# A change to a kernel

A Trainium2 kernel in raw Bass. Each change is traced through the code before it is run; then its result is given, and at the end why.

## The inputs

From the reference program:

~~~python
kernel_name = 'mk_recurrent_d1_jaxref_r4_e008f3'
_drawn_inputs = setup_inputs
def setup_inputs(seed: int=0):
    np.random.seed(seed)
    _w = jnp.asarray
    def _L0_attn_setup():
        import jax, jax.numpy as jnp
        import numpy as np
        D_MODEL = 256
        N_STATE = 256
        def _ssm_scan(A, B_x):
            a = jnp.broadcast_to(A, B_x.shape)
            def combine(c1, c2):
                a1, b1 = c1
                a2, b2 = c2
                return (a1 * a2, a2 * b1 + b2)
            _, h = jax.lax.associative_scan(combine, (a, B_x), axis=1)
            return h
        key = jax.random.key(seed)
        k_x, k_A, k_Bw, k_Bb, k_Cw, k_Cb = jax.random.split(key, 6)
        x = jax.random.normal(k_x, (8, 512, D_MODEL), dtype=jnp.float32)
        log_A = jax.random.normal(k_A, (N_STATE,), dtype=jnp.float32) * 0.1 - 1.0
        bnd_B = 1.0 / np.sqrt(D_MODEL)
        B_w = jax.random.uniform(k_Bw, (N_STATE, D_MODEL), minval=-bnd_B, maxval=bnd_B, dtype=jnp.float32)
        B_b = jax.random.uniform(k_Bb, (N_STATE,), minval=-bnd_B, maxval=bnd_B, dtype=jnp.float32)
        bnd_C = 1.0 / np.sqrt(N_STATE)
        C_w = jax.random.uniform(k_Cw, (D_MODEL, N_STATE), minval=-bnd_C, maxval=bnd_C, dtype=jnp.float32)
        C_b = jax.random.uniform(k_Cb, (D_MODEL,), minval=-bnd_C, maxval=bnd_C, dtype=jnp.float32)
        return {'x': x, 'log_A': log_A, 'B_w': B_w, 'B_b': B_b, 'C_w': C_w, 'C_b': C_b}
    _L0_attn_in = _L0_attn_setup()
    def _L0_ffn_setup():
        import jax, jax.numpy as jnp
        import numpy as np
        B, S, H, I, E, TOP_K = (1, 512, 256, 512, 8, 2)
        key = jax.random.key(seed)
        ks = jax.random.split(key, 6)
        x = jax.random.normal(ks[0], (B, S, H), dtype=jnp.float32)
        Wr = jax.random.normal(ks[1], (H, E), dtype=jnp.float32) * (1.0 / np.sqrt(H))
        br = jnp.zeros((E,), dtype=jnp.float32)
        W1 = jax.random.normal(ks[2], (E, H, I), dtype=jnp.float32) * (1.0 / np.sqrt(H))
        W3 = jax.random.normal(ks[3], (E, H, I), dtype=jnp.float32) * (1.0 / np.sqrt(H))
        W2 = jax.random.normal(ks[4], (E, I, H), dtype=jnp.float32) * (1.0 / np.sqrt(I))
        return {'x': x, 'Wr': Wr, 'br': br, 'W1': W1, 'W3': W3, 'W2': W2}
    _L0_ffn_in = _L0_ffn_setup()
    _d = {'L0_attn_x': _L0_attn_in['x'], 'L0_attn_log_A': _L0_attn_in['log_A'], 'L0_attn_B_w': _L0_attn_in['B_w'], 'L0_attn_B_b': _L0_attn_in['B_b'], 'L0_attn_C_w': _L0_attn_in['C_w'], 'L0_attn_C_b': _L0_attn_in['C_b'], 'L0_ffn_Wr': _L0_ffn_in['Wr'], 'L0_ffn_br': _L0_ffn_in['br'], 'L0_ffn_W1': _L0_ffn_in['W1'], 'L0_ffn_W3': _L0_ffn_in['W3'], 'L0_ffn_W2': _L0_ffn_in['W2']}
    _x0 = _d['L0_attn_x']
    _d['L0_attn_x'] = jax.random.normal(jax.random.fold_in(jax.random.key(seed), 1), (8, 1024, 256), dtype=_x0.dtype)
    del _x0
    return _d
def setup_inputs(seed=0):
    import zlib
    import numpy as np
    out = dict(_drawn_inputs(seed))
    spreads = {'L0_ffn_br': (0.0, 0.293)}
    factors = {'L0_attn_log_A': 64.0, 'L0_attn_B_b': 8.0, 'L0_attn_C_b': 6.491}
    for name, (base, spread) in spreads.items():
        noise = np.random.default_rng([zlib.crc32(name.encode()), seed]).standard_normal(out[name].shape)
        drawn = base * np.exp(spread * noise) if base else spread * noise
        out[name] = jnp.asarray(drawn.astype(out[name].dtype))
    for name, factor in factors.items():
        out[name] = (out[name] * factor).astype(out[name].dtype)
    return out
~~~

## The kernel

This version passes the check below. Parts that the changes do not touch are left out, as marked.

~~~python
from contextlib import ExitStack, contextmanager
import concourse.bass as bass
from concourse import mybir
P = 128
BATCH, SEQ, D = 8, 1024, 256
E, I = 8, 512
N_STATE = 256
EPS = 1e-5
T = BATCH * SEQ
TILES = T // P
CT = 4
CHUNKS = TILES // CT
CW = CT * P
KD = D // P
ROW = D + 2
KI = I // P
KN = N_STATE // P
TW = 2 * P
EXP_TILES = 2 * T // TW + E - 1
SLOT_TILES = EXP_TILES * TW // P
SLOTS = SLOT_TILES * P
PAIRS = 2 * TILES
W_COLS = 2 * KD * I + KI * D
W3_AT, W2_AT = KD * I, 2 * KD * I
W_PARTS = ((0, KD * I), (W3_AT, KD * I), (W2_AT, KI * D))
LO_AT = W2_AT
LN_GROUPS = ((0, 2), (2, 4), (4, 8), (8, 12), (12, 14), (14, 16))
LN_GROUP = [n for n, (a, b) in enumerate(LN_GROUPS) for c in range(a, b)]
XN_HOME = CHUNKS - 2
# ... lines 30 to 42 stand in the diff
        yield n * step + start
def build(nc, x, log_A, B_w, B_b, C_w, C_b, Wr, br, W1, W3, W2, out):
    f32, f32r, bf16, i32 = mybir.dt.float32, mybir.dt.float32r, mybir.dt.bfloat16, mybir.dt.int32
    ALU, ACT, AX = mybir.AluOpType, mybir.ActivationFunctionType, mybir.AxisListType
    x_v = x.rearrange("b (j p) d -> p (b j) d", p=P)
    out_v = out.rearrange("b (j p) d -> p (b j) d", p=P)
    xn_rows = nc.dram_tensor("xn_rows", [T + TW, ROW], f32).ap()
    xn_v = xn_rows[0:T, 0:D].rearrange("(j p) d -> p j d", p=P)
    weights_v = xn_rows[0:T, D:ROW].rearrange("(j p) k -> p j k", p=P)
    y_rows = nc.dram_tensor("y_rows", [T + TW, D], f32).ap()
    y_v = y_rows[0:T, :].rearrange("(j p) d -> p j d", p=P)
    ctx = ExitStack()
    with ctx:
        def sb(name, shape, dt, where=ctx):
            return where.enter_context(nc.sbuf_tensor(name, shape, dt))
        def sem(name):
            return ctx.enter_context(nc.semaphore(name))
        x_sb = sb("x_sb", [P, TILES, D], f32)
        h_sb = sb("h_sb", [P, BATCH * KN * SEQ], f32)
        ident = sb("ident", [P, P], f32)
        token_idx = sb("token_idx", [P, SLOT_TILES], i32)
        choice_of = sb("choice_of", [P, SLOT_TILES], f32)
        new_expert = sb("new_expert", [P, EXP_TILES], i32)
        weights = sb("weights", [P, TILES, 2], f32)
        A_sb = sb("A_sb", [P, KN], f32)
        Bb_sb = sb("Bb_sb", [P, KN], f32)
        with ExitStack() as head:
            xnT = sb("xnT", [P, CHUNKS, KD, CW], f32, head)
            scratch = sb("scratch", [P, 2 * CT * D], f32, head)
            BwT = sb("BwT", [P, KD, N_STATE], f32, head)
            Wr_sb = sb("Wr_sb", [P, KD, E], f32, head)
            Wr_q = sb("Wr_q", [P, KD, Q], f32, head)
            stats = sb("stats", [P, 4, CT, 6], f32, head)
            meanvar = sb("meanvar", [P, CHUNKS, CT, 2], f32, head)
            rstd = sb("rstd", [P, CHUNKS, CT], f32, head)
# ... lines 78 to 86 stand in the diff
            xg = sb("xg", [P, XG_RING, 2, ROW], f32, mid)
            xh = sb("xh", [P, KD * TW], f32r, mid)
            xl = sb("xl", [P, KD * TW], f32r, mid)
            hbuf = sb("hbuf", [P, KI * TW], f32, mid)
            hh = sb("hh", [P, 2, KI * TW], f32r, mid)
            hl = sb("hl", [P, 2, KI * TW], f32r, mid)
            y_sb = sb("y_sb", [P, Y_RING, 2, D], f32, mid)
            y_low = sb("y_low", [P, 2, D], f32, mid)
            w_slot = sb("w_slot", [P, SLOT_TILES], f32, mid)
        with ExitStack() as tail:
            Cw_raw = sb("Cw_raw", [P, KD, N_STATE], f32, tail)
            Cb_raw = sb("Cb_raw", [P, D], f32, tail)
            CwT = sb("CwT", [P, KN * D], f32, tail)
            Cb_rows = sb("Cb_rows", [P, 2 * D], f32r, tail)
            Cb_hi = sb("Cb_hi", [P, D], f32r, tail)
            pick = sb("pick", [P, P], f32r, tail)
            pad_to_weights = sb("pad_to_weights", [P, W_COLS - 2 * KN * D - 4 * D - P], f32, tail)
            yy = sb("yy", [P, CHUNKS, CT * D], f32, tail)
        del pad_to_weights
# ... lines 106 to 112 stand in the diff
            at = cursor[0]
            cursor[0] += cols
            assert cursor[0] <= BATCH * KN * SEQ
            v = h_sb[:, at:at + cols]
            return v if dt == f32 else v.bitcast(dt)
        Bw_raw = xnT[:, CHUNKS - 1, 0, :].rearrange("p (k d) -> p k d", k=KN)
# ... lines 119 to 141 stand in the diff
        bank = [ctx.enter_context(nc.psum_tensor(f"bank{n}", [P, 512], f32)) for n in range(8)]
        ps_logitsT, ps_logits = bank[6], (bank[4], bank[5], bank[7], bank[6])
        ps_rank, ps_count = bank[5], bank[6]
        ps_edges, ps_hist, ps_cum, ps_val = bank[7], bank[5], bank[6], bank[7]
        ps_gate, ps_up, ps_xT, ps_y = (bank[0], bank[1]), (bank[2], bank[3]), bank[4], (bank[5], bank[7])
        x_loaded = [sem(f"x_loaded{c}") for c in range(CHUNKS)]
        small_loaded = sem("small_loaded")
        bw_loaded = sem("bw_loaded")
        xn_stored = [sem(f"xn_stored{b}") for b in range(BATCH)]
        consts_ready = sem("consts_ready")
        pool_step = sem("pool_step")
        A_ready = sem("A_ready")
        BwT_psum, BwT_ready = sem("BwT_psum"), sem("BwT_ready")
        stats_ready, meanvar_ready, root_ready, rstd_ready = sem("stats_ready"), sem("meanvar_ready"), sem("root_ready"), sem("rstd_ready")
        xn_dve_ready, xn_pool_ready, xn_act_ready = sem("xn_dve_ready"), sem("xn_pool_ready"), sem("xn_act_ready")
        xnT_psum, xnT_ready, router_done = sem("xnT_psum"), sem("xnT_ready"), sem("router_done")
        Wr_ready, logitsT_ready, logits_psum = sem("Wr_ready"), sem("logitsT_ready"), sem("logits_psum")
# ... lines 159 to 168 stand in the diff
        raw_loaded = [sem(f"raw_loaded{n}") for n in (1, 3, 2)]
        w_high = [sem(f"w_high{n}") for n in (1, 3, 2)]
        w_low = [sem(f"w_low{n}") for n in (1, 3, 2)]
        xg_loaded = [sem(f"xg_loaded{q}") for q in range(XG_RING)]
        xT_psum, xh_ready, xl_ready = sem("xT_psum"), sem("xh_ready"), sem("xl_ready")
        gate_psum, up_psum, silu_ready, h_ready = sem("gate_psum"), sem("up_psum"), sem("silu_ready"), sem("h_ready")
        hh_ready, hl_ready = sem("hh_ready"), sem("hl_ready")
        tile_done, y_low_ready, y_ready = sem("tile_done"), sem("y_low_ready"), sem("y_ready")
        slot_weighed = sem("slot_weighed")
        y_stored = [sem(f"y_stored{q}") for q in range(Y_RING)]
        scan_done = sem("scan_done")
        c_loaded, rows_cleared, CwT_psum = sem("c_loaded"), sem("rows_cleared"), sem("CwT_psum")
        CwT_ready, Cb_hi_ready, Cb_ready = sem("CwT_ready"), sem("Cb_hi_ready"), sem("Cb_ready")
        y_loaded = [sem(f"y_loaded{c}") for c in range(CHUNKS)]
        s_psum = sem("s_psum")
        g_ready, u_ready, out_ready = sem("g_ready"), sem("u_ready"), sem("out_ready")
        out_stored = sem("out_stored")
        def h_half(g0, q):
            return h_sb[:, bass.ds(g0 * SEQ, KN * SEQ)].rearrange("p (m s) -> p m s", m=KN)[:, :, q * CW:(q + 1) * CW]
        def wait_apart(eng, semaphore, value):
            eng.wait_ge(semaphore, value)
            eng.sem_inc(waits_passed, 1)
        def w_part(n, low):
            at, cols = W_PARTS[n]
            if n == 2:
                return W_sb[:, 2 * at:2 * (at + cols)].rearrange("p (k s d) -> p k s d", k=KI, s=2)[:, :, low, :]
            return W_sb[:, low * LO_AT + at:low * LO_AT + at + cols]
        def raw_part(n):
            at, cols = W_PARTS[n]
# ... lines 198 to 200 left out
        def _(eng):
# ... lines 202 to 207 left out
            for c in range(CHUNKS):
                wait_xn(c)
                eng.dma_start(xn_v[:, c * CT:(c + 1) * CT, :], xn_of(c)).then_inc(xn_stored[c // 2], 16)
            W_v = (W1.rearrange("e (k p) i -> p e k i", p=P), W3.rearrange("e (k p) i -> p e k i", p=P),
                   W2.rearrange("e (k p) d -> p e k d", p=P))
            def zero_rows():
                eng.wait_ge(zeros_ready, 1)
                for n in range(ZERO_PARTS):
                    j = TILES // ZERO_PARTS
                    eng.dma_start(y_v[:, n * j:(n + 1) * j, :], zeros[:, 0:D].unsqueeze(1).broadcast_to([P, j, D])).then_inc(rows_zeroed, 16)
                for rows in (xn_rows, y_rows):
# ... lines 219 to 233 stand in the diff
            for row in CB_ROWS:
                eng.dma_start(Cb_raw[row:row + 1, :], C_b.rearrange("(a n) -> a n", a=1)).then_inc(c_loaded, 16)
            eng.wait_ge(tile_done, EXP_TILES)
            for q in range(Y_RING):
                eng.wait_ge(y_stored[q], 32 * len(range(q, EXP_TILES, Y_RING)))
# ... lines 239 to 243 left out
            for n in range(2):
                at = (CHUNKS - 1) * CT + n * CT // 2
                eng.wait_ge(out_ready, 2 * CHUNKS - 1 + n)
                eng.dma_start(out_v[:, at:at + CT // 2, :], x_sb[:, at:at + CT // 2, :]).then_inc(out_stored, 16)
            eng.wait_ge(out_stored, 16 * (CHUNKS + 1))
        @block.gpsimd
        def _(eng):
            done = [0]
            def link(ins):
                done[0] += 1
                ins.then_inc(pool_step, 1)
                eng.wait_ge(pool_step, done[0])
            for m in (ident, before):
                eng.memset(m[:, :], 0.0 if m is ident else 1.0).then_inc(pool_step, 1)
            eng.memset(ones, 1.0)
# ... lines 259 to 268 stand in the diff
            eng.affine_select(out=ident[:, :], in_=ident[:, :], compare_op=ALU.not_equal, fill=1.0, base=0,
                              pattern=[[-1, P]], channel_multiplier=1)
            eng.affine_select(out=before, in_=before, compare_op=ALU.is_gt, fill=0.0, base=0,
                              pattern=[[1, P]], channel_multiplier=-1).then_inc(consts_ready, 1)
            for c in range(CHUNKS):
                wait_apart(eng, rstd_ready, LN_GROUP[c] + 1)
                for t in POOL_TILES:
# ... lines 276 to 282 stand in the diff
            tile_no = iota_f[:, 0:EXP_TILES]
            link(eng.tensor_scalar(pool_t, tile_no, starts[:, 1:2], None, ALU.is_equal))
            for e in range(2, E):
                link(eng.tensor_scalar(pool_u, tile_no, starts[:, e:e + 1], float(e), ALU.is_equal, ALU.mult))
# ... lines 287 to 293 stand in the diff
                                           in_offset=bass.IndirectOffsetOnAxis(ap=token_idx[:, 2 * i + t:2 * i + t + 1], axis=0))\
                       .then_inc(xg_loaded[i % XG_RING], 16)
            def scatter(i):
                wait_apart(eng, y_ready, i + 1)
                if i:
                    eng.wait_ge(y_stored[(i - 1) % Y_RING], 32 * ((i - 1) // Y_RING + 1))
                for t in range(2):
                    eng.indirect_dma_start(out=y_rows,
                                           out_offset=bass.IndirectOffsetOnAxis(ap=token_idx[:, 2 * i + t:2 * i + t + 1], axis=0),
                                           in_=y_sb[:, i % Y_RING, t, :], in_offset=None, bounds_check=T + TW - 1, oob_is_err=True,
                                           compute_op=ALU.add)\
                       .then_inc(y_stored[i % Y_RING], 16)
            eng.wait_ge(tables_ready, 1)
# ... lines 307 to 313 stand in the diff
            for i in range(EXP_TILES):
                if i + XG_RING < EXP_TILES:
                    wait_apart(eng, slot_weighed, i + 1)
                    gather(i + XG_RING)
                scatter(i)
        @block.scalar
        def _(eng):
# ... lines 321 to 324 left out
            eng.dma_start(br_sb[:, :], br.rearrange("(a e) -> a e", a=1).broadcast_to([P, E])).then_inc(small_loaded, 16)
            def keep_xnT(c):
                eng.wait_ge(xnT_psum, c + 1)
                for k in range(KD):
                    last = eng.activation(xnT[:, c, k, :], bank[c % 2 * 2 + k][:, :], ACT.Copy)
                last.then_inc(xnT_ready, 1)
            def keep_logits(g):
# ... lines 332 to 334 left out
                eng.activation(logitsT[:, g % 2 * CW:(g % 2 + 1) * CW], ps_logitsT[:, :], ACT.Copy).then_inc(logitsT_ready, 1)
            def take_root(n):
                a, b = LN_GROUPS[n]
                eng.wait_ge(meanvar_ready, n + 1)
                eng.activation(root[:, a * CT:b * CT].rearrange("p (c t) -> p c t", t=CT), meanvar[:, a:b, :, 1], ACT.Sqrt,
                               bias=eps_sb[:, :]).then_inc(root_ready, 1)
            def scale_xn(c):
                eng.wait_ge(rstd_ready, LN_GROUP[c] + 1)
                for t in ACT_TILES:
                    last = eng.activation(xn_of(c)[:, t, :], x_sb[:, c * CT + t, :], ACT.Identity,
                                          scale=rstd[:, c, t:t + 1], bias=shift[:, c, t:t + 1])
# ... lines 346 to 349 left out
            eng.activation(BwT[:, :, :], bank[5][:, :].rearrange("p (k n) -> p k n", k=KD), ACT.Copy).then_inc(BwT_ready, 1)
            eng.wait_ge(small_loaded, 64)
            eng.activation(Wr_q[:, :, 0:E], Wr_sb[:, :, :], ACT.Copy).then_inc(Wr_ready, 1)
# ... lines 353 to 357 left out
                    take_root(LN_GROUP[c + 1])
                if c >= 7 and c % 4 == 3:
                    keep_logits(c // 4 - 1)
            keep_xnT(CHUNKS - 1)
# ... lines 362 to 368 stand in the diff
            for c in range(BX_BEFORE):
                if c == 2:
                    eng.wait_ge(top2_ready, 1)
                    eng.activation(weights[:, :, 1], m2, ACT.Exp).then_inc(ratio_ready, 1)
                if c == 3:
                    eng.activation(A_sb[:, :], A_sb[:, :], ACT.Sigmoid).then_inc(A_ready, 1)
                    eng.wait_ge(weights_ready, 1)
# ... lines 376 to 403 stand in the diff
                return eng.value_load(new_expert[0:1, bass.ds(i, 1)], min_val=0, max_val=E - 1)
            def high_if(e, n):
# ... lines 406 to 423 stand in the diff
            def silu(i, n):
                if not isinstance(i, int) or i:
                    eng.wait_ge(hl_ready, 2 * i + (n - 1))
                eng.wait_ge(gate_psum, 2 * i + (n + 1))
# ... lines 428 to 431 left out
            def keep_y_low(i):
                eng.wait_ge(slot_weighed, i + 1)
                for t in range(2):
                    eng.activation(y_low[:, t, :], ps_y[t][:, D:2 * D], ACT.Identity, scale=w_slot[:, bass.ds(2 * i + t, 1)]).then_inc(y_low_ready, 1)
# ... lines 436 to 475 left out
            eng.wait_ge(tile_done, EXP_TILES)
# ... lines 477 to 481 left out
        def _(eng):
            done = [0]
            def link(ins, between=lambda: None):
                done[0] += 1
                ins.then_inc(dve_step, 1)
                between()
                eng.wait_ge(dve_step, done[0])
# ... lines 489 to 498 left out
            def invert_root(n, a, b, between):
                mean, var = meanvar[:, a:b, :, 0], meanvar[:, a:b, :, 1]
                r0, t0, t1 = (v[:, at + a * CT:at + b * CT].rearrange("p (c t) -> p c t", t=CT)
# ... lines 502 to 508 left out
                eng.scalar_tensor_tensor(out=shift[:, a:b, :], in0=mean, scalar=-1.0, in1=r, op0=ALU.mult, op1=ALU.mult).then_inc(rstd_ready, 1)
# ... lines 510 to 528 left out
            def tiles(v):
# ... lines 530 to 535 left out
            eng.wait_ge(xn_stored[BATCH - 1], 32)
# ... lines 537 to 553 left out
            eng.tensor_tensor(m2, m2, m1, ALU.subtract).then_inc(top2_ready, 1)
# ... lines 555 to 559 left out
            eng.tensor_tensor(w2, w2, w1, ALU.subtract).then_inc(weights_ready, 1)
# ... lines 561 to 572 left out
            link(eng.tensor_scalar(base, starts, float(TW), None, ALU.mult))
            eng.tensor_tensor(T3, T3, per_expert(base), ALU.add)
            link(eng.tensor_tensor(T0, T0, per_expert(base), ALU.add))
            eng.tensor_tensor(T1, T1, T3, ALU.mult).then_inc(slots_ready, 1)
            link(eng.tensor_tensor(T2, T2, T3, ALU.mult))
            by_choice = slot.rearrange("p (j k) -> p j k", k=2)
            eng.tensor_reduce(by_choice[:, :, 0], T1, AX.X, ALU.add)
            link(eng.tensor_reduce(by_choice[:, :, 1], T2, AX.X, ALU.add))
            def halves(value, value_i, part, lo, hi):
                link(eng.tensor_copy(value_i, value))
                link(eng.tensor_single_scalar(part, value_i, P - 1, ALU.bitwise_and))
                link(eng.tensor_copy(lo, part))
                link(eng.tensor_single_scalar(part, value_i, 7, ALU.logical_shift_right))
                link(eng.tensor_copy(hi, part))
            halves(slot, slot_i, part_i, slot_lo, slot_hi)
# ... lines 588 to 629 stand in the diff
                return eng.value_load(new_expert[0:1, bass.ds(i, 1)], min_val=0, max_val=E - 1)
            def low_if(e, n):
                with eng.If(e > 0):
                    eng.wait_ge(w_high[n], e + 1)
                    low(n)
            def x_low(i, q):
                eng.wait_ge(xh_ready, i + 1)
                eng.tensor_tensor(xl[:, :], ps_xT[:, :], xh[:, :].bitcast(f32), ALU.subtract).then_inc(xl_ready, 1)
                for t in range(2):
                    at = bass.ds(2 * i + t, 1)
                    last = eng.scalar_tensor_tensor(out=w_slot[:, at], in0=xg[:, q, t, D + 1:D + 2], scalar=choice_of[:, at],
                                                    in1=xg[:, q, t, D:D + 1], op0=ALU.mult, op1=ALU.add)
                last.then_inc(slot_weighed, 1)
            def mul_up(i, n):
# ... lines 644 to 646 left out
                eng.tensor_tensor(half, half, ps_up[n][:, :], ALU.mult).then_inc(h_ready, 1)
            def h_low(i, r, n):
                cols = slice(n * 512, (n + 1) * 512)
                eng.wait_ge(hh_ready, 2 * i + (n + 1))
                eng.tensor_tensor(hl[:, r, cols], hbuf[:, cols], hh[:, r, cols].bitcast(f32), ALU.subtract).then_inc(hl_ready, 1)
# ... lines 652 to 659 left out
            def expert_step(i, n, stored=None, w2=True, gate=True, xT=True):
# ... lines 661 to 672 left out
                if xT:
                    x_low(i + 2, (n + 2) % XG_RING)
                h_low(i + 1, 1 - r, 0)
                if xT:
                    low_if(e_next, 1)
                h_low(i + 1, 1 - r, 1)
            for n in range(2):
                eng.wait_ge(w_high[n], 1)
                low(n)
            x_low(0, 0)
            eng.wait_ge(w_high[2], 1)
            low(2)
            expert_step(-1, 3, w2=False)
            eng.wait_ge(A_ready, 1)
            eng.wait_ge(bx_ready, 2 * CHUNKS)
            def step_and_scan(i0, n, **how):
                expert_step(i0 + n, n, **how)
                h_b = h_sb[:, bass.ds(i0 * (KN * SEQ // 4), KN * SEQ)]
                at = n * CW
                if n % 2:
                    eng.wait_ge(scan_done, i0 + n)
                eng.tensor_tensor_scan(h_b[:, at:at + CW], A_sb[:, n // 2:n // 2 + 1].broadcast_to([P, CW]),
                                       h_b[:, at:at + CW], h_b[:, at - 1:at] if n % 2 else 0.0,
                                       ALU.mult, ALU.add).then_inc(scan_done, 1)
# ... lines 697 to 710 left out
            eng.wait_ge(dve_step, done[0])
# ... lines 712 to 718 left out
            for n in range(2):
                eng.tensor_tensor(Cb_rows[low, n * D:(n + 1) * D], Cb_raw[low, :], Cb_hi[low, :].bitcast(f32), ALU.subtract).then_inc(Cb_ready, 1)
            def apply(c):
                eng.wait_ge(g_ready, c + 1)
                for n, b in enumerate(S_BANKS[c % len(S_BANKS)]):
                    two = yy[:, c, n * 512:(n + 1) * 512]
                    eng.wait_ge(s_psum, 2 * c + n + 1)
                    eng.tensor_tensor(two, two, bank[b][:, :], ALU.mult).then_inc(u_ready, 1)
            def add_x(c, n):
                eng.wait_ge(u_ready, 2 * c + n + 1)
                x_g = x_sb[:, c * CT + n * CT // 2:c * CT + (n + 1) * CT // 2, :].rearrange("p t d -> p (t d)")
                eng.tensor_tensor(x_g, yy[:, c, n * 512:(n + 1) * 512], x_g, ALU.add).then_inc(out_ready, 1)
# ... lines 731 to 738 left out
        def _(eng):
# ... lines 740 to 764 left out
            def transpose_logits(g):
                eng.wait_ge(logitsT_ready, g + 1)
                for t in range(CT):
                    at = g % 2 * CW + t * P
# ... lines 769 to 782 left out
            def make_bx(c, q, reused, between=lambda n: None):
                for m in range(KN):
                    if reused:
                        eng.wait_ge(bx_ready, 2 * c + m - 3)
                    for k in range(KD):
                        last = eng.matmul(bank[2 * q + m][:, :], BwT[:, k, m * P:(m + 1) * P],
                                          xnT[:, bass.ds(c, 1), k, :].rearrange("p a c -> p (a c)"), start=k == 0, stop=k == KD - 1)
                        if k < KD - 1:
                            between(m * KD + k)
                    last.then_inc(bx_psum, 1)
                    between(m * KD + KD - 1)
            for c in range(3):
                make_bx(c, c % 2, c >= 2)
            eng.wait_ge(top2_ready, 1)
            eng.matmul(ps_rank[:, :], before, tab[3], start=True, stop=True)
            eng.matmul(ps_count[:, :], ones, tab[3], start=True, stop=True).then_inc(rank_psum, 1)
            for c in range(3, 5):
                make_bx(c, c % 2, True)
            eng.wait_ge(slots_ready, 1)
# ... lines 802 to 834 stand in the diff
                    for t in range(2):
                        last = eng.transpose(ps_xT[:, k * TW + t * P:k * TW + (t + 1) * P], xg[:, r, t, k * P:(k + 1) * P], ident[:, :])
                last.then_inc(xT_psum, 1)
            def product(o, w_at, done):
                for m in range(KI):
                    part = o[m // 2][:, m % 2 * TW:(m % 2 + 1) * TW]
                    for k in range(KD):
                        at = w_at + k * I + m * P
                        high, low = W_sb[:, at:at + P], W_sb[:, LO_AT + at:LO_AT + at + P]
# ... lines 844 to 846 left out
                        last = eng.matmul(part, high, x_l, start=False, stop=k == KD - 1)
                    if m % 2:
                        last.then_inc(done, 1)
# ... lines 850 to 859 left out
            def down(i, r, first=False, last=False):
                if last:
                    eng.wait_ge(hl_ready, 2 * i + 2)
                    eng.wait_ge(w_low[2], E)
# ... lines 864 to 867 left out
                for t in range(2):
                    for k in range(KI):
                        at = 2 * (W2_AT + k * D)
# ... lines 871 to 901 left out
            eng.wait_ge(scan_done, 4 * BATCH)
# ... lines 903 to 916 left out
            for c in range(CHUNKS):
                if c == 2:
                    eng.wait_ge(y_ready, EXP_TILES)
# ... lines 920 to 935 left out
~~~

## The check

Each version is built for the chip and then run in the instruction-level simulator with its race detector on. The run must end, and the outputs must be finite and agree with the reference within bounds. A version can fail by a data race, a semaphore race, a deadlock, NaN or inf, wrong values, a read of memory that it has not written, or a refusal by the build. The simulator fills memory that was never written with NaN and refuses most reads of bytes that still belong to an earlier tile. The race detector takes semaphore waits and drains, with what follows from them, as order. Queue order serves between TensorE's matmuls and transposes, except in the row-tile case below; on another engine it does not order a compute instruction's write after an earlier compute instruction's read, whatever the distance. It also counts as data races, when nothing orders them, two engines on one PSUM bank and 32-partition quadrant, reads included; two matmuls from different row tiles of one tiling mode into one bank and quadrant; and two Pool instructions in which different Q7 cores both read or both write the same 16 partitions, the cores being counted from each operand's start partition. A wait on an engine's compute instruction covers its earlier compute instructions. Most reads of SBUF or PSUM bytes last written under another tensor's name are refused, padding included.

## Change 1, to the kernel above

~~~diff
--- before.py
+++ after.py
@@ -30,13 +30,13 @@
 DVE_TILES, POOL_TILES, ACT_TILES = (0,), (1,), (2, 3)
 Q = 32
 LOWEST = -3.0e38
-XG_RING, Y_RING, OH_RING = 4, 2, 8
+XG_RING, Y_RING, OH_RING = 4, 2, 3
 CB_ROWS = (0, 32)
 S_BANKS = ((0, 1), (2, 3), (4, 6), (5, 7))
-BX_BEFORE = 8
 ZERO_PARTS = 4
-BX_PAIRS = PAIRS // (CHUNKS - BX_BEFORE)
-ACT_PAIRS = (5, 13)
+BX_BEFORE, BX_AFTER = 7, 12
+BATCH_TILES = 4
+BATCHES = TILES // BATCH_TILES
 @contextmanager
 def loop(eng, start, end, step):
     with eng.Fori(0, (end - start) // step) as n:
@@ -78,9 +78,7 @@
             shift = sb("shift", [P, CHUNKS, CT], f32, head)
             br_sb = sb("br_sb", [P, E], f32, head)
             eps_sb = sb("eps_sb", [P, 1], f32, head)
-            distance = sb("distance", [P, 2, SLOT_TILES], bf16, head)
-            minus_val = sb("minus_val", [P, 1], f32, head)
-            zero_bf = sb("zero_bf", [P, SLOT_TILES], bf16, head)
+            zero_bf = sb("zero_bf", [P, 2 * SLOT_TILES], bf16, head)
         with ExitStack() as mid:
             raw = sb("raw", [P, W_COLS], f32, mid)
             W_sb = sb("W_sb", [P, 2 * W_COLS], f32r, mid)
@@ -106,7 +104,7 @@
         def xn_of(c):
             part = h_sb[:, c * CT * D:(c + 1) * CT * D] if c < XN_HOME else scratch[:, (c - XN_HOME) * CT * D:(c - XN_HOME + 1) * CT * D]
             return part.rearrange("p (t d) -> p t d", t=CT)
-        zeros = xnT[:, 3, 0, 0:ROW]
+        zeros = xnT[:, 2, 0, 0:ROW]
         tab = [scratch[:, n * 512:(n + 1) * 512] for n in range(4)]
         cursor = [(BATCH - 1) * KN * SEQ]
         def late(cols, dt=f32):
@@ -119,23 +117,31 @@
         root, newton = xnT[:, CHUNKS - 1, 1, 0:TILES], xnT[:, CHUNKS - 1, 1, TILES:3 * TILES]
         before = late(P)
         ones = late(P)
-        iota_bf = late(SLOT_TILES // 2, bf16)
+        iota_two = late(SLOT_TILES, bf16)
         iota_f = late(SLOT_TILES)
-        token_val = late(2)
+        token_val = late(1)
         rank_desc = late(E)
         slot = tab[3][:, 2 * SLOT_TILES:2 * SLOT_TILES + PAIRS]
-        slot_lo, slot_hi = late(PAIRS), late(PAIRS)
+        slot_lo, slot_hi = late(PAIRS // 2, bf16), late(PAIRS // 2, bf16)
         m1, m2 = late(TILES), late(TILES)
         key = tab[3][:, 512 - TILES:512]
         total, tiles_of, ends, starts, base = late(E), late(E), late(E), late(E), late(E)
         total_i = late(E, i32)
-        edge, edge_lo, edge_hi = late(4), late(4), late(4)
+        edge, edge_lo, edge_hi = late(4), late(2, bf16), late(2, bf16)
         edge_i, edge_part = late(4, i32), late(4, i32)
-        logitsT = h_sb[:, cursor[0]:cursor[0] + 2 * CW]
-        L_ring = late(OH_RING * P // 2, bf16).rearrange("p (r c) -> p r c", r=OH_RING)
-        R_ring = late(OH_RING * SLOT_TILES // 2, bf16).rearrange("p (r c) -> p r c", r=OH_RING)
+        logitsT = late(2 * CW)
+        def one_hot_places(flat, tiles, cols):
+            return flat[:, 0:tiles * 2 * cols].rearrange("p (n c k) -> p n c k", n=tiles, k=2)
+        edge_L = one_hot_places(logitsT[:, 0:CW].bitcast(bf16), 2, P)
+        edge_R = one_hot_places(logitsT[:, CW:2 * CW].bitcast(bf16), 2, SLOT_TILES) if 2 * SLOT_TILES <= CW else None
+        rings = xnT[:, 3:BX_BEFORE, :, :].rearrange("p c k n -> p (c k n)").bitcast(bf16)
+        L_cols, R_cols = 2 * BATCH_TILES * P, 2 * BATCH_TILES * SLOT_TILES
+        L_ring = [one_hot_places(rings[:, r * L_cols:(r + 1) * L_cols], BATCH_TILES, P) for r in range(OH_RING)]
+        R_ring = [one_hot_places(rings[:, OH_RING * L_cols + r * R_cols:OH_RING * L_cols + (r + 1) * R_cols], BATCH_TILES, SLOT_TILES)
+                  for r in range(OH_RING)]
         wide = [tab[1 + n // 3][:, (n % 3) * SLOT_TILES:(n % 3 + 1) * SLOT_TILES] for n in range(8)]
-        hist, cum, val, t0, t1, t2 = wide[0], wide[1], wide[2], wide[3], wide[4], wide[5]
+        hist, cum, val, t0, token_step = wide[0], wide[1], wide[2], wide[3], wide[4]
+        trash = hist
         t0_i, t1_i = wide[6].bitcast(i32), wide[7].bitcast(i32)
         slot_i, part_i = t0_i[:, 0:PAIRS], t1_i[:, 0:PAIRS]
         pool_u, pool_t, pool_v = (tab[0][:, n * SLOT_TILES:n * SLOT_TILES + EXP_TILES] for n in range(3))
@@ -159,10 +165,9 @@
         dve_step, waits_passed = sem("dve_step"), sem("waits_passed")
         top2_ready, rank_psum, slots_ready = sem("top2_ready"), sem("rank_psum"), sem("slots_ready")
         ratio_ready, weights_ready, w_stored = sem("ratio_ready"), sem("weights_ready"), sem("w_stored")
-        zeros_ready, rows_zeroed, trash_ready = sem("zeros_ready"), sem("rows_zeroed"), sem("trash_ready")
+        zeros_ready, rows_zeroed, token_step_ready = sem("zeros_ready"), sem("rows_zeroed"), sem("token_step_ready")
         edges_psum, edges_ready = sem("edges_psum"), sem("edges_ready")
-        hist_psum, hist_ready, cum_psum, cum_used = sem("hist_psum"), sem("hist_ready"), sem("cum_psum"), sem("cum_used")
-        onehot_act_ready, near_ready = sem("onehot_act_ready"), sem("near_ready")
+        hist_psum, hist_ready, cum_psum, cum_ready = sem("hist_psum"), sem("hist_ready"), sem("cum_psum"), sem("cum_ready")
         onehot_ready, onehot_used, table_psum, tables_ready = sem("onehot_ready"), sem("onehot_used"), sem("table_psum"), sem("tables_ready")
         tiles_ready = sem("tiles_ready")
         bx_psum, bx_ready = sem("bx_psum"), sem("bx_ready")
@@ -219,15 +224,16 @@
                     cols = rows.shape[1]
                     eng.dma_start(rows[T:T + TW, :].rearrange("(t p) d -> p t d", p=P),
                                   zeros[:, 0:cols].unsqueeze(1).broadcast_to([P, 2, cols])).then_inc(rows_zeroed, 16)
-            eng.wait_ge(bx_psum, 2 * 3)
+            eng.wait_ge(bx_psum, 2 * 2)
             for e in range(E):
                 for n, (at, cols) in enumerate(W_PARTS):
                     if e:
                         eng.wait_ge(w_low[n], e)
+                    elif n == 2:
+                        zero_rows()
+                        eng.wait_ge(rows_zeroed, 16 * (ZERO_PARTS + 2))
                     k = W_v[n].shape[2]
                     eng.dma_start(raw[:, at:at + cols].rearrange("p (k i) -> p k i", k=k), W_v[n][:, e, :, :]).then_inc(raw_loaded[n], 16)
-                if e == 0:
-                    zero_rows()
             for n in range(3):
                 eng.wait_ge(w_low[n], E)
             eng.dma_start(Cw_raw[:, :, :], C_w.rearrange("(k p) n -> p k n", p=P)).then_inc(c_loaded, 16)
@@ -259,10 +265,9 @@
             eng.memset(eps_sb[:, :], EPS)
             eng.memset(zero_bf[:, :], 0.0)
             eng.memset(Wr_q[:, :, :], 0.0)
-            eng.iota(iota_bf, [[1, SLOT_TILES]], base=0, channel_multiplier=0, allow_small_or_imprecise_dtypes=True)
+            eng.iota(iota_two, [[1, SLOT_TILES], [0, 2]], base=0, channel_multiplier=0, allow_small_or_imprecise_dtypes=True)
             eng.iota(iota_f, [[1, SLOT_TILES]], base=0, channel_multiplier=0, allow_small_or_imprecise_dtypes=True)
-            eng.iota(token_val, [[P, 2]], base=1, channel_multiplier=1, allow_small_or_imprecise_dtypes=True)
-            eng.iota(minus_val[:, :], [[0, 1]], base=-1 - P, channel_multiplier=-1, allow_small_or_imprecise_dtypes=True)
+            eng.iota(token_val, [[0, 1]], base=1, channel_multiplier=1, allow_small_or_imprecise_dtypes=True)
             eng.iota(rank_desc, [[-1, E]], base=E, channel_multiplier=0, allow_small_or_imprecise_dtypes=True)
             done[0] += 2
             eng.wait_ge(pool_step, done[0])
@@ -276,7 +281,7 @@
                     last = eng.tensor_scalar(xn_of(c)[:, t, :], x_sb[:, c * CT + t, :], meanvar[:, c, t, 0:1], rstd[:, c, t:t + 1],
                                              ALU.subtract, ALU.mult)
                 last.then_inc(xn_pool_ready, 1)
-            eng.wait_ge(bx_psum, 2 * 4)
+            eng.wait_ge(bx_psum, 2 * 3)
             eng.memset(zeros, 0.0).then_inc(zeros_ready, 1)
             eng.wait_ge(slots_ready, 1)
             eng.wait_ge(edges_psum, 1)
@@ -287,7 +292,10 @@
                 link(eng.tensor_tensor(pool_t, pool_t, pool_u, ALU.add))
             eng.tensor_copy(new_expert[:, :], pool_t).then_inc(tiles_ready, 1)
             eng.wait_ge(cum_psum, 1)
-            eng.iota(hist, [[0, EXP_TILES], [P, 2]], base=T, channel_multiplier=1, allow_small_or_imprecise_dtypes=True).then_inc(trash_ready, 1)
+            link(eng.iota(trash, [[0, EXP_TILES], [P, 2]], base=T, channel_multiplier=1, allow_small_or_imprecise_dtypes=True))
+            wait_apart(eng, cum_ready, 1)
+            link(eng.tensor_scalar(token_step, cum, float(P), -1.0, ALU.mult, ALU.add))
+            eng.tensor_tensor(token_step, token_step, trash, ALU.subtract).then_inc(token_step_ready, 1)
             def gather(i):
                 for t in range(2):
                     eng.indirect_dma_start(out=xg[:, i % XG_RING, t, :], out_offset=None, in_=xn_rows,
@@ -307,7 +315,7 @@
             for b in range(BATCH):
                 eng.wait_ge(xn_stored[b], 32)
             eng.wait_ge(rows_zeroed, 16 * (ZERO_PARTS + 2))
-            eng.wait_ge(bx_psum, 2 * CHUNKS)
+            eng.wait_ge(bx_psum, 2 * BX_AFTER)
             eng.wait_ge(w_stored, 16)
             for i in range(XG_RING):
                 gather(i)
@@ -362,7 +370,7 @@
             keep_logits(CHUNKS // 4 - 1)
             def keep_bx(c0, q, m):
                 eng.wait_ge(bx_psum, 2 * (c0 + q) + m + 1)
-                if isinstance(c0, int) and q == m == 0 and c0 < XN_HOME:
+                if q == m == 0 and c0 < XN_HOME:
                     eng.wait_ge(xn_stored[c0 // 2], 32)
                 eng.activation(h_half(c0, q)[:, m, :], bank[2 * q + m][:, :], ACT.Identity,
                                bias=Bb_sb[:, m:m + 1]).then_inc(bx_ready, 1)
@@ -376,28 +384,9 @@
                     eng.dma_start(weights_v, weights[:, :, :], allow_slow_non_contiguous=True).then_inc(w_stored, 16)
                 for m in range(KN):
                     keep_bx(c // 2 * 2, c % 2, m)
-            def one_hots(s, k):
-                r, n = ACT_PAIRS[k] % OH_RING, s * BX_PAIRS + ACT_PAIRS[k]
-                eng.wait_ge(onehot_used, n + 1)
-                for v, value in ((0, slot_lo), (1, slot_hi)):
-                    last = eng.activation(distance[:, v, :], iota_bf, ACT.Abs, bias=value[:, bass.ds(n, 1)], scale=-1.0)
-                last.then_inc(near_ready, 1)
-                eng.wait_ge(near_ready, s * len(ACT_PAIRS) + k + 1)
-                eng.activation(L_ring[:, r, :], distance[:, 0, 0:P], ACT.Relu, bias=token_val[:, 1:2], scale=minus_val[:, :])
-                eng.activation(R_ring[:, r, :], distance[:, 1, :], ACT.Relu, bias=ones[:, 0:1], scale=-1.0).then_inc(onehot_act_ready, 1)
-            def one_hots_and_bx(c0, q, keep=True):
+            for c in range(BX_BEFORE, BX_AFTER):
                 for m in range(KN):
-                    for k, at in enumerate(ACT_PAIRS):
-                        if at * KN // BX_PAIRS == m:
-                            one_hots(c0 + (q - BX_BEFORE), k)
-                    if keep:
-                        keep_bx(c0, q, m)
-            for b in range(BX_BEFORE // 2, BATCH):
-                eng.wait_ge(xn_stored[b], 32)
-            eng.wait_ge(hist_ready, 1)
-            with loop(eng, BX_BEFORE, CHUNKS - 2, 2) as c0:
-                for q in range(2):
-                    one_hots_and_bx(c0, q)
+                    keep_bx(c // 2 * 2, c % 2, m)
             def high(n):
                 eng.activation(w_part(n, 0), raw_part(n), ACT.Copy).then_inc(w_high[n], 1)
             def next_expert(i):
@@ -406,18 +395,16 @@
                 with eng.If(e > 0):
                     eng.wait_ge(raw_loaded[n], e * 16 + 16)
                     high(n)
-            for q in range(2):
-                one_hots_and_bx(CHUNKS - 2, q, keep=False)
-            eng.wait_ge(bx_psum, 2 * 9)
-            eng.wait_ge(rows_zeroed, 16 * (ZERO_PARTS + 2))
+            eng.wait_ge(table_psum, 1)
             for n in range(3):
                 eng.wait_ge(raw_loaded[n], 16)
                 high(n)
-            eng.wait_ge(tables_ready, 1)
-            eng.wait_ge(tiles_ready, 1)
-            for q in range(2):
+            for c in range(BX_AFTER, CHUNKS):
+                if c == CHUNKS - 2:
+                    eng.wait_ge(tables_ready, 1)
+                    eng.wait_ge(tiles_ready, 1)
                 for m in range(KN):
-                    keep_bx(CHUNKS - 2, q, m)
+                    keep_bx(c // 2 * 2, c % 2, m)
             def x_high(i):
                 eng.wait_ge(xT_psum, i + 1)
                 eng.activation(xh[:, :], ps_xT[:, :], ACT.Copy).then_inc(xh_ready, 1)
@@ -588,42 +575,39 @@
             eng.wait_ge(edges_psum, 1)
             link(eng.tensor_copy(edge, ps_edges[:, :].rearrange("p (g c) -> p g c", g=4)[:, :, 0]))
             halves(edge, edge_i, edge_part, edge_lo, edge_hi)
-            def one_hots(r, lo, hi, v, sem_ready):
-                if v is None:
-                    eng.tensor_scalar(L_ring[:, r, :], iota_bf[:, 0:P], lo, None, ALU.is_equal)
-                else:
-                    eng.tensor_scalar(L_ring[:, r, :], iota_bf[:, 0:P], lo, v, ALU.is_equal, ALU.mult)
-                eng.tensor_scalar(R_ring[:, r, :], iota_bf, hi, None, ALU.is_equal).then_inc(sem_ready, 1)
-            for g in range(4):
-                one_hots(g, edge_lo[:, g:g + 1], edge_hi[:, g:g + 1], None, edges_ready)
+            def one_hots(out, index, tiles, cols):
+                iota = iota_two[:, 0:2 * cols].rearrange("p (c k) -> p c k", k=2).unsqueeze(1).broadcast_to([P, tiles, cols, 2])
+                two = index.rearrange("p (n k) -> p n k", k=2).unsqueeze(2).broadcast_to([P, tiles, cols, 2])
+                return eng.tensor_tensor(out, iota, two, ALU.is_equal)
+            def batch(b):
+                r, at = b % OH_RING, slice(b * 2 * BATCH_TILES, (b + 1) * 2 * BATCH_TILES)
+                if b >= OH_RING:
+                    eng.wait_ge(onehot_used, b - OH_RING + 1)
+                def compare_hi():
+                    one_hots(R_ring[r], slot_hi[:, at], BATCH_TILES, SLOT_TILES)
+                link(one_hots(L_ring[r], slot_lo[:, at], BATCH_TILES, P), compare_hi)
+                flat = L_ring[r].rearrange("p n c k -> p (n c k)")
+                eng.tensor_scalar(flat, flat, token_val, None, ALU.mult).then_inc(onehot_ready, 1)
+            one_hots(edge_L, edge_lo, 2, P)
+            one_hots(edge_R, edge_hi, 2, SLOT_TILES).then_inc(edges_ready, 1)
             eng.wait_ge(hist_psum, 1)
             eng.tensor_copy(hist, ps_hist[:, 0:SLOT_TILES]).then_inc(hist_ready, 1)
+            batch(0)
             eng.wait_ge(cum_psum, 1)
             link(eng.tensor_tensor_scan(t0, ones[:, 0:1].broadcast_to([P, SLOT_TILES]), ps_cum[:, SLOT_TILES:2 * SLOT_TILES], 0.0, ALU.mult, ALU.add))
             link(eng.tensor_tensor(t0, t0, ps_cum[:, SLOT_TILES:2 * SLOT_TILES], ALU.subtract))
-            link(eng.tensor_tensor(cum, t0, ps_cum[:, 0:SLOT_TILES], ALU.add))
-            with eng.Fori(0, PAIRS // BX_PAIRS) as s:
-                for at in range(BX_PAIRS):
-                    if at not in ACT_PAIRS:
-                        n, r = s * BX_PAIRS + at, at % OH_RING
-                        eng.wait_ge(onehot_used, n + 1)
-                        one_hots(r, slot_lo[:, bass.ds(n, 1)], slot_hi[:, bass.ds(n, 1)], token_val[:, r % 2:r % 2 + 1], onehot_ready)
+            eng.tensor_tensor(cum, t0, ps_cum[:, 0:SLOT_TILES], ALU.add).then_inc(cum_ready, 1)
+            for b in range(1, BATCHES):
+                batch(b)
+            eng.wait_ge(token_step_ready, 1)
             eng.wait_ge(table_psum, 1)
-            link(eng.tensor_copy(val, ps_val[:, 0:SLOT_TILES]))
-            link(eng.tensor_scalar(t0_i, val, -1.0, 0.0, ALU.add, ALU.max))
-            eng.wait_ge(trash_ready, 1)
-            eng.scalar_tensor_tensor(out=hist, in0=val, scalar=1.0, in1=hist, op0=ALU.is_lt, op1=ALU.mult)
-            eng.tensor_scalar(val, val, 1.0, None, ALU.is_ge)
-            link(eng.tensor_single_scalar(t1_i, t0_i, P - 1, ALU.bitwise_and))
-            link(eng.tensor_copy(t0, t1_i))
-            link(eng.tensor_single_scalar(t1_i, t0_i, 7, ALU.logical_shift_right))
-            eng.tensor_copy(choice_of[:, :], t1_i)
-            link(eng.tensor_copy(t0_i, cum))
-            link(eng.tensor_single_scalar(t1_i, t0_i, TILES - 1, ALU.bitwise_and))
-            link(eng.tensor_copy(t2, t1_i))
-            link(eng.scalar_tensor_tensor(out=t0, in0=t2, scalar=float(P), in1=t0, op0=ALU.mult, op1=ALU.add))
-            link(eng.tensor_tensor(val, t0, val, ALU.mult))
-            eng.tensor_tensor(token_idx[:, :], val, hist, ALU.add).then_inc(tables_ready, 1)
+            first, second = ps_val[:, 0:SLOT_TILES], ps_val[:, SLOT_TILES:2 * SLOT_TILES]
+            link(eng.tensor_copy(val, first))
+            link(eng.tensor_tensor(val, val, second, ALU.add))
+            link(eng.scalar_tensor_tensor(out=t0, in0=val, scalar=1.0, in1=token_step, op0=ALU.is_ge, op1=ALU.mult))
+            link(eng.tensor_tensor(val, val, trash, ALU.add))
+            eng.tensor_tensor(token_idx[:, :], t0, val, ALU.add).then_inc(tables_ready, 1)
+            eng.tensor_scalar(choice_of[:, :], second, 1.0, None, ALU.is_ge)
             def low(n):
                 eng.tensor_tensor(w_part(n, 1), raw_part(n), w_part(n, 0).bitcast(f32), ALU.subtract).then_inc(w_low[n], 1)
             def next_expert(i):
@@ -802,33 +786,33 @@
             for g in range(4):
                 last = eng.transpose(ps_edges[:, g * P:(g + 1) * P], tab[0][:, g * P:(g + 1) * P], ident[:, :])
             last.then_inc(edges_psum, 1)
-            for c in range(5, 7):
+            for c in range(5, BX_BEFORE):
                 make_bx(c, c % 2, True)
-            eng.wait_ge(edges_ready, 4)
+            eng.wait_ge(edges_ready, 1)
             for g in range(4):
-                last = eng.matmul(ps_hist[:, 0:SLOT_TILES], L_ring[:, g, :], R_ring[:, g, :], start=g == 0, stop=g == 3)
+                last = eng.matmul(ps_hist[:, 0:SLOT_TILES], edge_L[:, g // 2, :, g % 2], edge_R[:, g // 2, :, g % 2], start=g == 0, stop=g == 3)
             last.then_inc(hist_psum, 1)
+            eng.matmul(ps_val[:, 0:2 * SLOT_TILES], zero_bf[:, 0:P], zero_bf[:, :], start=True, stop=False)
             eng.wait_ge(hist_ready, 1)
             eng.matmul(ps_cum[:, 0:SLOT_TILES], before, hist, start=True, stop=False)
             eng.matmul(ps_cum[:, 0:SLOT_TILES], ident[:, :], hist, start=False, stop=True)
             eng.matmul(ps_cum[:, SLOT_TILES:2 * SLOT_TILES], ones, hist, start=True, stop=True).then_inc(cum_psum, 1)
-            eng.matmul(ps_val[:, 0:SLOT_TILES], zero_bf[:, 0:P], zero_bf[:, :], start=True, stop=False).then_inc(onehot_used, OH_RING)
-            make_bx(7, 1, True)
-            def invert(s, at):
-                by_act = sum(a < at for a in ACT_PAIRS)
-                if at in ACT_PAIRS:
-                    eng.wait_ge(onehot_act_ready, s * len(ACT_PAIRS) + by_act + 1)
-                else:
-                    eng.wait_ge(onehot_ready, s * (BX_PAIRS - len(ACT_PAIRS)) + at - by_act + 1)
-                eng.matmul(ps_val[:, 0:SLOT_TILES], L_ring[:, at % OH_RING, :], R_ring[:, at % OH_RING, :],
-                           start=False, stop=False).then_inc(onehot_used, 1)
-            with eng.Fori(0, (CHUNKS - BX_BEFORE) // 2) as s:
-                for q in range(2):
-                    def some_pairs(n):
-                        for k in range(BX_PAIRS // 4):
-                            invert(s * 2 + q, n * (BX_PAIRS // 4) + k)
-                    make_bx(s * 2 + (BX_BEFORE + q), q, True, between=some_pairs)
-            eng.matmul(ps_val[:, 0:SLOT_TILES], zero_bf[:, 0:P], zero_bf[:, :], start=False, stop=True).then_inc(table_psum, 1)
+            def invert(b):
+                eng.wait_ge(onehot_ready, b + 1)
+                for n in range(BATCH_TILES):
+                    for k in range(2):
+                        last = eng.matmul(ps_val[:, k * SLOT_TILES:(k + 1) * SLOT_TILES], L_ring[b % OH_RING][:, n, :, k],
+                                          R_ring[b % OH_RING][:, n, :, k], start=False, stop=False)
+                last.then_inc(onehot_used, 1)
+            for c in range(BX_BEFORE, BX_AFTER):
+                def some_batches(n):
+                    at, of = (c - BX_BEFORE) * KN * KD + n, (BX_AFTER - BX_BEFORE) * KN * KD
+                    for b in range(at * BATCHES // of, (at + 1) * BATCHES // of):
+                        invert(b)
+                make_bx(c, c % 2, True, between=some_batches)
+            eng.matmul(ps_val[:, 0:2 * SLOT_TILES], zero_bf[:, 0:P], zero_bf[:, :], start=False, stop=True).then_inc(table_psum, 1)
+            for c in range(BX_AFTER, CHUNKS):
+                make_bx(c, c % 2, True)
             def transpose_x(r, loaded):
                 eng.wait_ge(xg_loaded[r], loaded)
                 for k in range(KD):
~~~

### Trace

1. The diff, in order.
- Constants: `OH_RING` 3, `BX_BEFORE, BX_AFTER = 7, 12`, `BATCH_TILES` 4, `BATCHES` 16.
- `distance` and `minus_val` go; `zero_bf` doubles.
- `zeros` moves to `xnT[:, 2]`; the one-hot rings move to `xnT[:, 3:7]`; edge one-hots go into `logitsT`; `token_val` has one column; the slot halves become bf16.
- Semaphores `trash_ready`, `cum_used`, `onehot_act_ready`, `near_ready` go; `token_step_ready`, `cum_ready` come.
- Sync: raw weights wait on `bx_psum` 4, with zeroing before W2.
- Pool: `trash`, `token_step`, an earlier gather.
- Scalar: one-hots go; the weight copies wait on `table_psum`.
- Vector: batched one-hots and a new formula for `token_idx` and `choice_of`.
- PE: `ps_val` now has two halves.

2. Sizes. T = 8192, TILES = 64, EXP_TILES = 64 + 7 = 71, SLOT_TILES = 142. `xnT[:, 3:7]` has 4 × 1024 fp32 = 8192 bf16. `L_cols` = 1024 and `R_cols` = 1136, so three of each take 6480: they fit. `edge_R` needs 568 of 1024 bf16. `ps_val` uses 284 of 512 fp32, inside bank 7.

3. Do the rings overwrite live `xnT` data? `batch(0)` follows `eng.wait_ge(hist_psum, 1)`, and PE issues that group after `make_bx` of chunks 0 to 6. The Trainium skill's TensorE page states that matmuls complete in program order, so chunks 3 to 6 have been read. Safe.

4. Does W2's load destroy `zeros`? Laid out in order, `raw` is 3072 fp32, which covers chunks 0 to 2; W2 takes chunk 2. For e = 0, W1 and W3 need chunks 0 and 1, which `bx_psum` 4 gives. Before W2, `zero_rows()` runs and all of `rows_zeroed` is awaited; `zeros` itself is written only after `bx_psum` 6. Ordered.

5. Do the weight copies hit the rings? `W_sb` spans chunks 3 to 8. `high(n)` waits on `table_psum`, which follows every `invert` and `make_bx` up to chunk 11. The DVE ring writes lead through `onehot_ready` to that group. Closed. `xg` spans 9216 to 11280, which is chunks 9 to 11, and the gather waits on `bx_psum` 24, chunks 0 to 11. Closed.

6. Ring counts. `batch(b)` for b ≥ 3 waits `onehot_used` ≥ b − 2: batch 3 waits for 1, batch 15 for 13. `invert(b)` waits `onehot_ready` ≥ b + 1. `some_batches` divides 16 over 20 calls: at = 0 gives none, at = 1 gives batch 0, at = 19 gives batch 15. DVE's `batch(0)` comes before its `cum_psum` wait, and PE issues the cum matmuls before any `invert`. Pool's `cum_ready` wait precedes `token_step_ready`, whose waiter on DVE comes after `cum_ready` is incremented. No cycle.

7. `trash` is `hist`. Pool writes it after `cum_psum`, when PE has read it. `token_step` is `wide[4]`, in `tab[2]`; `cum_ready` covers DVE's earlier use of T2. Bank 7 is read as edges by DVE before `edges_ready`, which PE awaits before the zeroing matmul. Closed.

8. `choice_of` is written last, after the `tables_ready` increment, with no `link`. `x_low(0, 0)` reads it on DVE after `xh_ready`. The printed chain to `xh_ready` goes through the gather and `tables_ready`, which precede that write. The Trainium skill says a same-engine read after write on VectorE needs a semaphore or an intervening op. Two `low` ops and the `xl` op intervene, so the chip's stale case is remote, but no printed semaphore orders it. This remains a possible race; PE's order between `w_low` waits and the first transpose is left out.

9. Now the values. With `token_val` = p + 1, an occupied slot has `first + second` = p + 1, and an empty one 0. `choice_of` = `second` ≥ 1 gives 1 for the second choice. Both are right and exact: values up to 128 fit bf16, and slot halves up to 141 do too.

10. Which tile number enters? Pool forms `token_step` = 128·cum − 1 − trash. DVE forms (val ≥ 1)·token_step + val + trash. For an occupied slot that is 128·cum − 1 + p + 1 = 128·cum + p. For an empty slot it is trash, from T to T + 255, in range. So `cum` itself must be the token tile, 0 to 63.

11. Is it? The edges come from `tab[0]`: four 128-column transposes, column 0 of each, hence 512 values, one for each of 8 experts × 64 tiles. `T0` receives `per_expert(base)` just before, so the edges of expert e lie from `base` of e on. The histogram places every edge with weight one, in the old code and the new. `ps_cum` takes an inclusive prefix over the low part (`before` plus `ident`), and the scan minus its own term adds the earlier columns. So `cum` is the number of edges at or before a slot, over all experts.

12. By hand: a slot of expert 0, tile 5 gives 5, since the mask read the tile directly. A slot of expert 1, tile 5 has all 64 edges of expert 0 behind it: 69. Expert 7, tile 63 gives 511. The removed code had `eng.tensor_single_scalar(t1_i, t0_i, TILES - 1, ALU.bitwise_and)` on `cum`, which brings 69 back to 5. Does an added line restore it? `eng.tensor_scalar(token_step, cum, float(P), -1.0, ALU.mult, ALU.add)` has no modulus; the `hist` copy is unchanged, and neither `edge` nor `base` is altered. The lines that make `T0` before the base are left out but unchanged, and counting does not depend on column order.

13. Consequence. Expert 1, tile 5, partition 0 gets row 69·128 = 8832. `xn_rows` has T + TW = 8448 rows, so the index lies outside it; by expert 7 indices approach 65535. The gather passes `token_idx` with `in_=xn_rows` and no bounds check, and the scatter has `bounds_check=T + TW - 1, oob_is_err=True`. The first four gathers may all lie in expert 0 and be in range; those of experts 2 to 7 cannot be.

14. Weighing. The lost reduction modulo 64 is certain for every expert after the first and shows as an out-of-bounds row in an indirect DMA. The `choice_of` ordering is a lesser, possible race, met earlier if the detector counts it. Wrong values would need the bad rows to be tolerated, which the scatter forbids. The forecast is an out-of-bounds access.

Verdict before the run: it reads memory that it has not written, or goes out of bounds (chance of passing: 12 in 100).

### Result

The version failed with a data race.

~~~text
RaceCondition: Single-core race (core 0)
READ(choice_of) without proper synchronization with prior op WRITE(choice_of) which is DVE instruction #288, but this READ is only synchronized with DVE instructions through #287.
Prior Instruction I-2754 : DVE TensorScalarPtr out=[dt.float32@choice_of_set:[[142, 128], [1, 142]]] in=[dt.float32@bank7_set+142:[[512, 128], [1, 142]], 1] op0=AluOpType.is_ge reverse0=False op1=AluOpType.bypass reverse1=False apply_transpose=False is_tensor_scalar_addr=False is_scalar_tensor_tensor=False is_tensor_tensor_scan=False negate_second_output=False 
Current Instruction I-2761 : DVE TensorScalarPtr out=[dt.float32@w_slot_set:[[142, 128], [1, 1]]] in=[dt.float32@xg_set+257:[[2064, 128], [1, 1]], dt.float32@choice_of_set:[[142, 128], [1, 1]], dt.float32@xg_set+256:[[2064, 128], [1, 1]]] op0=AluOpType.mult reverse0=False op1=AluOpType.add reverse1=False apply_transpose=False is_tensor_scalar_addr=False is_scalar_tensor_tensor=True is_tensor_tensor_scan=False negate_second_output=False 
~~~

## Trying a fix

Step 8 found this race: instruction #288 is the trailing `choice_of` write, and `tables_ready` covers #287 only, so the `w_slot` read is unordered. The write must precede that increment. Steps 11 to 13 found a second fault, the lost `TILES - 1` mask on `cum`; it is mended too.

~~~diff
--- before.py
+++ after.py
@@ -597,5 +597,8 @@
             link(eng.tensor_tensor_scan(t0, ones[:, 0:1].broadcast_to([P, SLOT_TILES]), ps_cum[:, SLOT_TILES:2 * SLOT_TILES], 0.0, ALU.mult, ALU.add))
             link(eng.tensor_tensor(t0, t0, ps_cum[:, SLOT_TILES:2 * SLOT_TILES], ALU.subtract))
-            eng.tensor_tensor(cum, t0, ps_cum[:, 0:SLOT_TILES], ALU.add).then_inc(cum_ready, 1)
+            link(eng.tensor_tensor(cum, t0, ps_cum[:, 0:SLOT_TILES], ALU.add))
+            link(eng.tensor_copy(t0_i, cum))
+            link(eng.tensor_single_scalar(t1_i, t0_i, TILES - 1, ALU.bitwise_and))
+            eng.tensor_copy(cum, t1_i).then_inc(cum_ready, 1)
             for b in range(1, BATCHES):
                 batch(b)
@@ -607,6 +610,6 @@
             link(eng.scalar_tensor_tensor(out=t0, in0=val, scalar=1.0, in1=token_step, op0=ALU.is_ge, op1=ALU.mult))
             link(eng.tensor_tensor(val, val, trash, ALU.add))
+            eng.tensor_scalar(choice_of[:, :], second, 1.0, None, ALU.is_ge)
             eng.tensor_tensor(token_idx[:, :], t0, val, ALU.add).then_inc(tables_ready, 1)
-            eng.tensor_scalar(choice_of[:, :], second, 1.0, None, ALU.is_ge)
             def low(n):
                 eng.tensor_tensor(w_part(n, 1), raw_part(n), w_part(n, 0).bitcast(f32), ALU.subtract).then_inc(w_low[n], 1)
~~~

The increment on `token_idx` now covers `choice_of`, and the gather chain carries it to `x_low`. The mask turns 69 into 5 before Pool reads `cum`. Its integer scratch, `wide[6]` and `wide[7]`, lies below `slot` and was last used by linked `halves` steps; each new dependence is linked. The remaining risk is a fault in left-out lines that the early stop hid, such as a reused tensor later in the expert loop. Chance of passing: 83 in 100.

The patched version passed the check.

The pass confirms that the increment on `token_idx` covers the `choice_of` write once that write stands above it. The patch cures the race; for that it gives up only signalling `tables_ready` before `choice_of` is written. The write did not have to precede that increment: left below it and wrapped in `link`, it would also be ordered before the `w_slot` read. That version was not run. The mask gives back three DVE instructions on the way to `cum_ready`, a small part of the change. No run tested that hunk alone, and the patched version was not run on a chip.

## Why change 1 failed

A compute instruction's increment covers its own instruction and the earlier compute instructions on its engine, not a later one. The check's text gives this rule, and also says that only semaphore waits and drains, with what follows from them, count as order on DVE. Before the change, `eng.tensor_copy(choice_of[:, :], t1_i)` stood above the `tables_ready` increment, which covered it.

On a chip this pair is probably harmless. The Trainium skill's VectorE page measured stale same-engine reads between consecutive ops and says one intervening DVE op removes them; here two `low` ops and the `xl` subtraction intervene. It still says that a same-engine read after write is treated as needing a semaphore. Harm was not run.

The trace in hindsight. Step 8 found the pair and stated that "no printed semaphore orders it". It nevertheless weighed the pair by the chip's stale case, and step 14 called it "a lesser, possible race". Under the check intervening ops close nothing, and the missing wait holds on every schedule.

The order of events also pointed there. `x_low(0, 0)` consumes the first gather, and step 13 itself allowed that the first four gathers may be in range. The race could therefore come before any bad row.

The second fault in steps 10 to 13 stands by the arithmetic. Its effect in the failing version was not run. The patched version does not have it, since the mask is applied to `cum` before `cum_ready`.

To carry over. When a change moves a write below the increment that used to cover it, trace each reader's wait back to that increment, even on the same VectorE queue. Under this check, ops in between do not replace a semaphore.
